# A change to a kernel

A Trainium2 kernel in Tile for eight cores. Each change is traced through the code before it is run; then its result is given, and at the end why.

## The inputs

From the reference program:

~~~python
kernel_name = 'mk_xattn_ffn_d1_seqx_r4_c6fb13'
~~~

The reference program's inputs, by name, type and shape, before any split over the cores:

~~~text
x: bfloat16 [4, 512, 256]
ctx_1024: bfloat16 [4, 1024, 256]
L0_xattn_Wq: bfloat16 [256, 256]
L0_xattn_bq: bfloat16 [256]
L0_xattn_Wo: bfloat16 [256, 256]
L0_xattn_bo: bfloat16 [256]
L0_ffn_wg1: bfloat16 [256, 64]
L0_ffn_bg1: bfloat16 [64]
L0_ffn_wg2: bfloat16 [64, 40]
L0_ffn_bg2: bfloat16 [40]
L0_ffn_We: bfloat16 [20, 256, 256]
L0_ffn_be: bfloat16 [20, 256]
~~~

## The kernel

This version passes the check below.

~~~python
from contextlib import ExitStack
import concourse.bass as bass
import concourse.tile as tile
from concourse import mybir
BF = mybir.dt.bfloat16
F32 = mybir.dt.float32
AF = mybir.ActivationFunctionType
OP = mybir.AluOpType
ET = mybir.EngineType
E = 20
def input_shard_spec():
    return {
        "x": (("core_a", "core_b"), None, None),
        "ctx_1024": (("core_a", "core_b"), None, None),
        "L0_xattn_Wq": ("hbm", None),
        "L0_xattn_bq": ("hbm",),
    }
def kernel(tc, ins, outs):
    nc = tc.nc
    ins = {k: v[tuple(slice(None) for _ in v.shape)] for k, v in ins.items()}
    x, ctx = ins["x"], ins["ctx_1024"]
    out = outs[0]
    with ExitStack() as es:
        cp = es.enter_context(tc.sbuf_pool(name="const", bufs=1))
        wp = es.enter_context(tc.sbuf_pool(name="work", bufs=2))
        pp = es.enter_context(tc.sbuf_pool(name="pexp", bufs=4))
        ps_o = es.enter_context(tc.psum_pool(name="ps_o", bufs=1))
        ps_t = es.enter_context(tc.psum_pool(name="ps_t", bufs=1))
        ps_e = es.enter_context(tc.psum_pool(name="ps_e", bufs=2))
        ps_s_stack = es.enter_context(ExitStack())
        ps_s = ps_s_stack.enter_context(tc.psum_pool(name="ps_s", bufs=2))
        es.enter_context(tc.manual_schedule(engines={ET.PE, ET.Activation, ET.DVE, ET.Pool, ET.SP}))
        V, A, P, T = nc.vector, nc.scalar, nc.gpsimd, nc.tensor
        x_sb = cp.tile([128, 4, 256], BF, name="x_sb")
        wq_sb = cp.tile([128, 256], BF, name="wq_sb")
        ctx_sb = cp.tile([128, 8, 256], BF, name="ctx_sb")
        cr = ctx[0].rearrange("(p n) d -> p n d", n=8)
        wo_sb = cp.tile([128, 2, 256], BF, name="wo_sb")
        xo_sb = cp.tile([128, 2, 256], BF, name="xo_sb")
        we_sb = cp.tile([128, E, 2, 256], BF, name="we_sb")
        wer = ins["L0_ffn_We"].rearrange("e (p k) o -> p e k o", k=2)
        bq_c = cp.tile([128, 1], BF, name="bq_c")
        bo_b = cp.tile([128, 256], BF, name="bo_b")
        wg1_sb = cp.tile([128, 2, 128], BF, name="wg1_sb")
        bg1_c = cp.tile([128, 1], BF, name="bg1_c")
        wg2_sb = cp.tile([128, E], BF, name="wg2_sb")
        bg2_b = cp.tile([128, E], BF, name="bg2_b")
        be_sb = cp.tile([128, 256], BF, name="be_sb")
        ident = cp.tile([128, 128], BF, name="ident")
        msk = cp.tile([128, 8], F32, name="msk")
        vt = cp.tile([128, 8, 8, 18], BF, name="vt")
        eps = cp.tile([128, 1], F32, name="eps")
        c128 = cp.tile([128, 128], BF, name="c128")
        gbp = [cp.tile([128, 128], BF, name=f"gbp{c}") for c in range(2)]
        A.preload_act_table_set("natural_log_exp_and_others")
        xr = x[0].rearrange("(p n) d -> p n d", n=4)
        nc.sync.dma_start(out=x_sb[:, 0:2], in_=xr[:, 0:2])
        nc.scalar.dma_start(out=x_sb[:, 2:4], in_=xr[:, 2:4])
        nc.scalar.dma_start(out=wq_sb[:], in_=ins["L0_xattn_Wq"])
        nc.sync.dma_start(out=ctx_sb[:, 0:4], in_=cr[:, 0:4])
        nc.scalar.dma_start(out=ctx_sb[:, 4:8], in_=cr[:, 4:8])
        nc.sync.dma_start(out=bq_c[:], in_=ins["L0_xattn_bq"].unsqueeze(1))
        nc.sync.dma_start(out=wo_sb[:], in_=ins["L0_xattn_Wo"].rearrange("(n p) d -> p n d", p=128))
        warm = cp.tile([128, 512], BF, name="warm")
        V.memset(warm[:], 0.0)
        V.memset(eps[:], 1e-5)
        V.memset(c128[:], 1.0 / 128)
        P.memset(ident[:], 1.0)
        P.affine_select(out=ident[:], in_=ident[:], pattern=[[1, 128]], base=0, channel_multiplier=-1,
                        compare_op=OP.is_equal, fill=0.0)
        P.memset(msk[:], 1.0)
        P.affine_select(out=msk[:], in_=msk[:], pattern=[[-16, 8]], base=0,
                        channel_multiplier=1, compare_op=OP.is_ge, fill=0.0)
        P.affine_select(out=msk[:], in_=msk[:], pattern=[[16, 8]], base=15,
                        channel_multiplier=-1, compare_op=OP.is_ge, fill=0.0)
        P.memset(vt[:, :, :, 16:18], 1.0)
        hmask = cp.tile([128, 128], BF, name="hmask")
        P.tensor_copy(out=hmask[:].rearrange("p (h e) -> p h e", e=16), in_=msk[:].unsqueeze(2).broadcast_to([128, 8, 16]))
        mhalf = cp.tile([128, 1], F32, name="mhalf")
        P.memset(mhalf[:], -0.5)
        P.memset(wg1_sb[:], 0.0)
        P.memset(wg2_sb[:], 0.0)
        P.memset(be_sb[:], 0.0)
        P.memset(bg1_c[:], 0.0)
        for c in range(2):
            P.memset(gbp[c][:], 0.0)
        nc.sync.dma_start(out=bo_b[:], in_=ins["L0_xattn_bo"].unsqueeze(0).broadcast_to([128, 256]))
        pid = nc.sync.partition_id()
        nc.sync.dma_start(out=xo_sb[:],
                          in_=x[0].rearrange("(u c p) d -> p u c d", u=2, p=128)[:, bass.ds(pid % 2, 1)])
        nc.sync.dma_start(out=wg1_sb[:, :, 0:64], in_=ins["L0_ffn_wg1"].rearrange("(p k) h -> p k h", k=2))
        nc.sync.dma_start(out=bg1_c[0:64], in_=ins["L0_ffn_bg1"].unsqueeze(1))
        nc.sync.dma_start(out=wg2_sb[0:64], in_=ins["L0_ffn_wg2"][:, 0:E])
        nc.sync.dma_start(out=bg2_b[:], in_=ins["L0_ffn_bg2"][0:E].unsqueeze(0).broadcast_to([128, E]))
        nc.sync.dma_start(out=be_sb[0:E], in_=ins["L0_ffn_be"][:, :])
        for i in range(4):
            nc.sync.dma_start(out=we_sb[:, 5 * i:5 * i + 5], in_=wer[:, 5 * i:5 * i + 5])
        pwarm = [ps_s.tile([128, 512], F32, name="s") for _ in range(2)]
        for i in range(6):
            T.matmul(pwarm[i % 2][:], warm[:, 0:128], warm[:], start=True, stop=True)
        wqT = cp.tile([128, 2, 128], BF, name="wqT")
        ctxT = cp.tile([128, 2, 1024], BF, name="ctxT")
        kT = cp.tile([128, 1024], BF, name="kT")
        bq_f = cp.tile([128, 1], F32, name="bq_f")
        bqm = cp.tile([128, 1], F32, name="bqm")
        xn = cp.tile([128, 4, 256], BF, name="xn")
        xnT = [cp.tile([128, 2, 256], BF, name=f"xnT{a}") for a in range(2)]
        qT = cp.tile([128, 512], BF, name="qT")
        qp = cp.tile([128, 8, 512], BF, name="qp")
        st = wp.tile([128, 4, 6], F32, name="st")
        mv = wp.tile([128, 4, 2], F32, name="mv")
        lnv = wp.tile([128, 4], F32, name="lnv")
        r1 = wp.tile([128, 4], F32, name="r1")
        pcs = {}
        def ctx_tp(hf):
            pc = ps_e.tile([128, 2, 512], BF, name="pe")
            for n in range(4 * hf, 4 * hf + 4):
                for k in range(2):
                    T.transpose(pc[:, k, (n % 4) * 128:(n % 4 + 1) * 128], ctx_sb[:, n, k * 128:(k + 1) * 128],
                                ident[:])
            pcs[hf] = pc
        def ctx_ev(hf):
            A.copy(out=ctxT[:, :, hf * 512:(hf + 1) * 512], in_=pcs[hf][:])
        def k_half(hf):
            pk = ps_o.tile([128, 512], F32, name="po")
            for k in range(2):
                T.matmul(pk[:], wqT[:, k], ctxT[:, k, hf * 512:(hf + 1) * 512], start=k == 0, stop=k == 1)
            A.activation(out=kT[:, hf * 512:(hf + 1) * 512], in_=pk[:], func=AF.Identity, bias=bq_f[:])
        def v_half(hf):
            pv = ps_t.tile([128, 4, 128], BF, name="pt")
            for n in range(4):
                T.transpose(pv[:, n], kT[:, (4 * hf + n) * 128:(4 * hf + n + 1) * 128], ident[:])
            V.tensor_copy(out=vt[:, 4 * hf:4 * hf + 4, :, 0:16], in_=pv[:].rearrange("p n (h e) -> p n h e", e=16))
        pt = ps_t.tile([128, 2, 128], BF, name="pt")
        for k in range(2):
            T.transpose(pt[:, k], wq_sb[:, k * 128:(k + 1) * 128], ident[:])
        A.copy(out=wqT[:], in_=pt[:])
        px = [ps_s.tile([128, 2, 256], BF, name="s") for _ in range(2)]
        for n in range(4):
            V.bn_stats(out=st[:, n], in_=x_sb[:, n])
        for n in range(4):
            V.bn_aggr(out=mv[:, n], in_=st[:, n])
        ctx_tp(0)
        A.activation(out=lnv[:], in_=mv[:, :, 1], func=AF.Ln, bias=eps[:])
        A.activation(out=r1[:], in_=lnv[:], func=AF.Exp, scale=-0.5)
        ctx_ev(0)
        V.tensor_copy(out=bq_f[:], in_=bq_c[:])
        V.tensor_tensor(out=bqm[:], in0=bq_f[:], in1=msk[:, 0:1], op=OP.mult)
        ctx_tp(1)
        ctx_ev(1)
        for n in range(4):
            V.tensor_scalar(out=xn[:, n], in0=x_sb[:, n], scalar1=mv[:, n, 0:1], scalar2=r1[:, n:n + 1],
                            op0=OP.subtract, op1=OP.mult)
            if n == 3:
                k_half(0)
            for k in range(2):
                T.transpose(px[n // 2][:, k, (n % 2) * 128:(n % 2 + 1) * 128], xn[:, n, k * 128:(k + 1) * 128],
                            ident[:])
            if n == 2:
                V.tensor_copy(out=xnT[0][:], in_=px[0][:])
        V.tensor_copy(out=xnT[1][:], in_=px[1][:])
        pq = [ps_s.tile([128, 256], F32, name="s") for _ in range(2)]
        for a in range(2):
            for k in range(2):
                T.matmul(pq[a][:], wqT[:, k], xnT[a][:, k], start=k == 0, stop=k == 1)
        V.tensor_scalar(out=qp[:, 0, 0:256], in0=pq[0][:], scalar1=bq_f[:], scalar2=msk[:, 0:1], op0=OP.add,
                        op1=OP.mult)
        A.activation(out=qp[:, 0, 256:512], in_=pq[1][:], func=AF.Identity, scale=msk[:, 0:1], bias=bqm[:])
        k_half(1)
        for a in range(2):
            V.tensor_scalar(out=qT[:, 256 * a:256 * a + 256], in0=pq[a][:], scalar1=bq_f[:], scalar2=None, op0=OP.add)
        stiles, ptiles, potiles = {}, {}, {}
        def S(u):
            h, kp = divmod(u, 4)
            s = ps_s.tile([128, 2, 512], F32, name="s")
            for g in range(2):
                kc = 2 * kp + g
                T.matmul(s[:, g], kT[:, kc * 128:(kc + 1) * 128], qp[:, h], start=True, stop=True)
            stiles[u] = s
        def EXP(u):
            p = pp.tile([128, 2, 512], BF, name="p")
            A.activation(out=p[:], in_=stiles.pop(u)[:], func=AF.Exp, scale=0.25)
            ptiles[u] = p
        def AV(u):
            h, kp = divmod(u, 4)
            if kp == 0:
                potiles[h] = ps_o.tile([128, 4, 17], F32, name="po")
            po, p = potiles[h], ptiles.pop(u)
            for g in range(2):
                for n in range(4):
                    T.matmul(po[:, n], p[:, g, n * 128:(n + 1) * 128], vt[:, 2 * kp + g, h, 0:17],
                             start=(kp == 0 and g == 0 and n == 0), stop=(kp == 3 and g == 1 and n == 3),
                             skip_group_check=True)
        att2 = cp.tile([128, 2, 9, 4, 16], BF, name="att")
        att = att2[:, 0]
        P.memset(att2[:, :, 8], 0.0)
        P.memset(att2[:, 1, 0:8], 0.0)
        sel = {}
        attT = [cp.tile([128, 2, 128], BF, name=f"attT{c}") for c in range(2)]
        def norm(h):
            po = potiles.pop(h)
            rz = wp.tile([128, 4], F32, name="rz")
            V.reciprocal(out=rz[:], in_=po[:, :, 16])
            V.tensor_tensor(out=att[:, h], in0=po[:, :, 0:16],
                            in1=rz[:].unsqueeze(2).broadcast_to([128, 4, 16]), op=OP.mult)
        def att_t(h, nh):
            pt = ps_t.tile([128, 128], BF, name="pt")
            src = att2[:].rearrange("p s h n d -> p (s h n d)")[:, bass.ds(sel["pe"] * 576 + 64 * h, 128)]
            T.transpose(pt[:], src, ident[:])
            for hh in range(nh):
                for jj in range(2):
                    src = pt[64 * hh:64 * hh + 64].rearrange("p (r a b) -> p b a r", a=2, b=2)[:, jj]
                    hl = (h + hh) % 4
                    V.tensor_copy(out=attT[h // 4][64 * jj:64 * jj + 64, :, 32 * hl:32 * hl + 32], in_=src)
        woT = cp.tile([128, 2, 256], BF, name="woT")
        bg1_f = cp.tile([128, 1], F32, name="bg1_f")
        y_bf = [cp.tile([128, 256], BF, name=f"y{c}") for c in range(2)]
        R = [dict(), dict()]
        def wo_t():
            pt = ps_t.tile([128, 2, 256], BF, name="pt")
            for a in range(2):
                for n in range(2):
                    T.transpose(pt[:, a, n * 128:(n + 1) * 128], wo_sb[:, n, 128 * a:128 * a + 128], ident[:])
            V.tensor_copy(out=woT[:], in_=pt[:])
        def late_consts():
            V.tensor_copy(out=bg1_f[:], in_=bg1_c[:])
        def pw_pre(c, pool, name):
            pw = pool.tile([128, 256], F32, name=name)
            T.matmul(pw[:], ident[:], xo_sb[:, c], start=True, stop=False, skip_group_check=True)
            T.matmul(pw[:], c128[:], bo_b[:], start=False, stop=False, skip_group_check=True)
            R[c]["pw"] = pw
        def wo(c):
            for a in range(2):
                T.matmul(R[c]["pw"][:], attT[c][:, a], woT[:, a], start=False, stop=a == 1, skip_group_check=True)
        def ln_stats(c):
            pw = R[c]["pw"]
            st2 = wp.tile([128, 6], F32, name="st2")
            mv2 = wp.tile([128, 2], F32, name="mv2")
            V.bn_stats(out=st2[:], in_=pw[:])
            V.bn_aggr(out=mv2[:], in_=st2[:])
            r2 = wp.tile([128, 1], F32, name="r2")
            if c == 0:
                ve = wp.tile([128, 1], F32, name="ve")
                V.tensor_scalar(out=ve[:], in0=mv2[:, 1:2], scalar1=1e-5, scalar2=None, op0=OP.add)
                P.tensor_tensor(out=r2[:], in0=ve[:], in1=mhalf[:], op=OP.pow)
            else:
                lv2 = wp.tile([128, 1], F32, name="lv2")
                A.activation(out=lv2[:], in_=mv2[:, 1:2], func=AF.Ln, bias=eps[:])
                A.activation(out=r2[:], in_=lv2[:], func=AF.Exp, scale=-0.5)
            R[c].update(mv=mv2, r2=r2)
        def ln_apply(c):
            xf = wp.tile([128, 256], BF, name="xf")
            V.tensor_scalar(out=xf[:], in0=R[c]["pw"][:], scalar1=R[c]["mv"][:, 0:1], scalar2=R[c]["r2"][:],
                            op0=OP.subtract, op1=OP.mult)
            R[c]["xf"] = xf
        def x1_copy(c):
            x1 = cp.tile([128, 256], F32, name=f"x1{c}")
            if c == 0:
                V.tensor_copy(out=x1[:], in_=R[c]["pw"][:])
            else:
                A.copy(out=x1[:], in_=R[c]["pw"][:])
            R[c]["x1"] = x1
        def xf_t(c):
            pt = ps_t.tile([128, 2, 128], BF, name="pt")
            xfr = R[c]["xf"][:].rearrange("p (a k) -> p k a", k=2)
            for k in range(2):
                T.transpose(pt[:, k], xfr[:, k], ident[:])
            xfT = cp.tile([128, 2, 128], BF, name=f"xfT{c}")
            V.tensor_copy(out=xfT[:], in_=pt[:])
            R[c]["xfT"] = xfT
        def h_mm(c):
            ph = ps_t.tile([128, 128], F32, name="pt")
            for k in range(2):
                T.matmul(ph[:], wg1_sb[:, k], R[c]["xfT"][:, k], start=k == 0, stop=k == 1)
            R[c]["ph"] = ph
        def gelu(c):
            gT = wp.tile([128, 128], BF, name="gT")
            A.activation(out=gT[:], in_=R[c]["ph"][:], func=AF.Gelu, bias=bg1_f[:])
            R[c]["gT"] = gT
        def logits(c):
            pl = ps_t.tile([128, E], F32, name="pt")
            T.matmul(pl[:], c128[:], bg2_b[:], start=True, stop=False)
            T.matmul(pl[:], R[c]["gT"][:], wg2_sb[:], start=False, stop=True)
            m8 = wp.tile([128, 8], F32, name="m8")
            V.max(out=m8[:], in_=pl[:])
            nm_ = wp.tile([128, 1], F32, name="nm")
            V.tensor_scalar(out=nm_[:], in0=m8[:, 0:1], scalar1=(-1.0 if c == 0 else -0.5), scalar2=None, op0=OP.mult)
            mk = wp.tile([128, E], F32, name="mk")
            V.tensor_scalar(out=mk[:], in0=pl[:], scalar1=m8[:, 1:2], scalar2=None, op0=OP.is_ge)
            R[c].update(pl=pl, m8=m8, nm=nm_, mk=mk)
        def sm_exp(c):
            ex = wp.tile([128, E], F32, name="ex")
            es_ = wp.tile([128, 1], F32, name="es")
            A.activation(out=ex[:], in_=R[c]["pl"][:], func=AF.Exp, bias=R[c]["nm"][:], accum_out=es_[:])
            R[c].update(ex=ex, es=es_)
        def sm_tanh(c):
            tn = wp.tile([128, E], F32, name="tn")
            A.activation(out=tn[:], in_=R[c]["pl"][:], func=AF.Tanh, scale=0.5, bias=R[c]["nm"][:])
            om = wp.tile([128, E], F32, name="om")
            V.tensor_scalar(out=om[:], in0=tn[:], scalar1=-1.0, scalar2=1.0, op0=OP.mult, op1=OP.add)
            V.reciprocal(out=om[:], in_=om[:])
            ex = wp.tile([128, E], F32, name="ex")
            es_ = wp.tile([128, 1], F32, name="es")
            V.scalar_tensor_tensor(out=ex[:], in0=tn[:], scalar=1.0, in1=om[:], op0=OP.add, op1=OP.mult,
                                   accum_out=es_[:])
            R[c].update(ex=ex, es=es_)
        def gates(c):
            r = R[c]
            rs = wp.tile([128, 1], F32, name="rs")
            V.reciprocal(out=rs[:], in_=r["es"][:])
            gt = wp.tile([128, E], F32, name="gt")
            V.scalar_tensor_tensor(out=gt[:], in0=r["ex"][:], scalar=rs[:], in1=r["mk"][:], op0=OP.mult, op1=OP.mult)
            r.update(gt=gt)
        def gb_copy(c):
            V.tensor_copy(out=gbp[c][:, 0:E], in_=R[c]["gt"][:])
        def gb_t(c):
            pt = ps_t.tile([128, 128], BF, name="pt")
            T.transpose(pt[:], gbp[c][:], ident[:])
            gbT = wp.tile([128, 128], BF, name="gbT")
            V.tensor_copy(out=gbT[:], in_=pt[:])
            R[c]["gbT"] = gbT
        U = [cp.tile([128, E, 256], BF, name=f"U{c}") for c in range(2)]
        acc = [cp.tile([128, 256], F32, name=f"acc{i}") for i in range(3)]
        py = {}
        def ex_mm(c, e2, pool, nm):
            pe = pool.tile([128, 512], F32, name=nm)
            for k in range(2):
                T.matmul(pe[:], R[c]["xfT"][:, k], we_sb[:, 2 * e2:2 * e2 + 2, k], start=k == 0, stop=k == 1)
            return pe
        def ev_plain(c, e2, pe, eng):
            dst = U[c][:, 2 * e2:2 * e2 + 2].rearrange("p e o -> p (e o)")
            if eng is A:
                A.copy(out=dst, in_=pe[:])
            else:
                V.tensor_copy(out=dst, in_=pe[:])
        def ev_gated(c, e2, pe):
            for j in range(2):
                e = 2 * e2 + j
                A.activation(out=U[c][:, e], in_=pe[:, 256 * j:256 * j + 256], func=AF.Copy,
                             scale=R[c]["gt"][:, e:e + 1])
        def stt(c, e, src, dst, add):
            V.scalar_tensor_tensor(out=dst, in0=src, scalar=R[c]["gt"][:, e:e + 1], in1=add, op0=OP.mult, op1=OP.add)
        def add_in(c, es_, lhs):
            for e in es_:
                T.matmul(py[c][:], lhs(e), U[c][:, e], start=False, stop=False, skip_group_check=True)
        def be_in(c):
            t = ps_o.tile([128, 256], F32, name="po")
            T.matmul(t[:], R[c]["gbT"][:], be_sb[:], start=True, stop=False, skip_group_check=True)
            py[c] = t
        first = [True, True]
        def sttA(src, e):
            i = e % 2
            if i == 1 and first[1]:
                V.tensor_scalar(out=acc[1][:], in0=src, scalar1=R[0]["gt"][:, e:e + 1], scalar2=None, op0=OP.mult)
            else:
                stt(0, e, src, acc[i][:], R[0]["x1"][:] if i == 0 and first[0] else acc[i][:])
            first[i] = False
        def exA_evac(e2):
            ev_plain(0, e2, ex_mm(0, e2, ps_e, "pe"), V)
        def exA_U(e2):
            for j in range(2):
                sttA(U[0][:, 2 * e2 + j], 2 * e2 + j)
        def exA_gated(e2):
            pe = ex_mm(0, e2, ps_e, "pe")
            for j in range(2):
                sttA(pe[:, 256 * j:256 * j + 256], 2 * e2 + j)
        def qp_mask(h):
            V.tensor_scalar(out=qp[:, h], in0=qT[:], scalar1=msk[:, h:h + 1], scalar2=None, op0=OP.mult)
        sq = cp.tile([128, 3, 512], BF, name="sq")
        nrm = cp.tile([128, 3], F32, name="nrm")
        flag = cp.tile([128, 1], mybir.dt.int32, name="flag")
        def g_sq(i):
            src = qT[:] if i == 0 else kT[:, 512 * i - 512:512 * i]
            P.tensor_tensor(out=sq[:, i], in0=src, in1=src, op=OP.mult)
            P.tensor_scalar(out=sq[:, i], in0=sq[:, i], scalar1=1e30, scalar2=None, op0=OP.min)
        def g_mm(i):
            ps = ps_e.tile([128, 512], F32, name="pe")
            T.matmul(ps[:], hmask[:], sq[:, i], start=True, stop=True)
            V.reduce_max(out=nrm[:, i:i + 1], in_=ps[:], axis=mybir.AxisListType.X)
        def g_flag():
            k2 = wp.tile([128, 1], F32, name="k2")
            V.tensor_tensor(out=k2[:], in0=nrm[:, 1:2], in1=nrm[:, 2:3], op=OP.max)
            b1 = wp.tile([128, 1], F32, name="b1")
            V.tensor_tensor(out=b1[:], in0=nrm[:, 0:1], in1=k2[:], op=OP.mult)
            V.tensor_scalar(out=b1[:], in0=b1[:], scalar1=65536.0, scalar2=None, op0=OP.is_gt)
            bad = wp.tile([128, 1], BF, name="bad")
            V.scalar_tensor_tensor(out=bad[:], in0=k2[:], scalar=1e8, in1=b1[:], op0=OP.is_gt, op1=OP.max)
            ps = ps_e.tile([128, 1], F32, name="pe")
            T.matmul(ps[:], c128[:], bad[:], start=True, stop=True)
            V.tensor_scalar(out=flag[:], in0=ps[:], scalar1=0.0, scalar2=None, op0=OP.is_gt)
        def guard():
            fl = nc.values_load(flag[0:1, 0:1], min_val=0, max_val=1,
                                skip_runtime_bounds_check_because="the flag is a comparison result, 0 or 1")
            sel["pe"] = fl
            with tc.If(fl != 0, preferred_fallthrough_block=False):
                with tc.For_i(0, 32, 1) as i:
                    mx = wp.tile([128, 2], F32, name="mx")
                    sc = [ps_e.tile([128, 512], F32, name="pe") for _ in range(2)]
                    for a in range(2):
                        T.matmul(sc[a][:], qp[:].rearrange("p h q -> p (h q)")[:, bass.ds(i * 128, 128)],
                                 kT[:, 512 * a:512 * a + 512], start=True, stop=True)
                        V.reduce_max(out=mx[:, a:a + 1], in_=sc[a][:], axis=mybir.AxisListType.X)
                    nmx = wp.tile([128, 1], F32, name="nmx")
                    V.tensor_tensor(out=nmx[:], in0=mx[:, 0:1], in1=mx[:, 1:2], op=OP.max)
                    V.tensor_scalar(out=nmx[:], in0=nmx[:], scalar1=-0.25, scalar2=None, op0=OP.mult)
                    ep = wp.tile([128, 8, 128], BF, name="ep")
                    for a in range(2):
                        A.activation(out=ep[:, 4 * a:4 * a + 4].rearrange("p c k -> p (c k)"), in_=sc[a][:],
                                     func=AF.Exp, scale=0.25, bias=nmx[:])
                    pt = ps_t.tile([128, 8, 128], BF, name="pt")
                    for kc in range(8):
                        T.transpose(pt[:, kc], ep[:, kc], ident[:])
                    eT = wp.tile([128, 8, 128], BF, name="eT")
                    V.tensor_copy(out=eT[:], in_=pt[:])
                    vh = wp.tile([128, 8, 17], BF, name="vh")
                    V.tensor_copy(out=vh[:], in_=vt[:].rearrange("p c h e -> p c (h e)")[:, :, bass.ds((i // 4) * 18, 17)])
                    o = ps_e.tile([128, 17], F32, name="pe")
                    for kc in range(8):
                        T.matmul(o[:], eT[:, kc], vh[:, kc], start=kc == 0, stop=kc == 7)
                    rz = wp.tile([128, 1], F32, name="rzs")
                    V.reciprocal(out=rz[:], in_=o[:, 16:17])
                    V.tensor_scalar(out=att2[:].rearrange("p s h n d -> p (s h n d)")[:, bass.ds(i * 16 + 576, 16)],
                                    in0=o[:, 0:16], scalar1=rz[:], scalar2=None, op0=OP.mult)
        fill = {u: [] for u in range(32)}
        pre = {u: [] for u in range(32)}
        def at(u, f, *a):
            fill[u].append(lambda: f(*a))
        for h in range(2, 8):
            at(h - 2, qp_mask, h)
        at(1, g_sq, 0)
        at(1, g_sq, 1)
        at(1, g_sq, 2)
        at(3, wo_t)
        at(4, g_mm, 0)
        at(5, g_mm, 1)
        at(6, g_mm, 2)
        at(7, g_flag)
        at(5, late_consts)
        at(13, guard)
        at(14, att_t, 0, 2)
        at(16, att_t, 2, 2)
        at(17, pw_pre, 0, ps_t, "pt")
        at(18, wo, 0)
        at(18, ln_stats, 0)
        at(18, ln_apply, 0)
        at(18, x1_copy, 0)
        at(20, xf_t, 0)
        pre[21].append(lambda: h_mm(0))
        at(21, lambda: A.preload_act_table_set("gelu_and_others"))
        at(21, gelu, 0)
        at(21, lambda: A.preload_act_table_set("natural_log_exp_and_others"))
        at(21, exA_evac, 0)
        at(21, exA_evac, 1)
        at(21, logits, 0)
        at(21, exA_evac, 2)
        at(21, exA_evac, 3)
        at(22, sm_exp, 0)
        at(22, gates, 0)
        at(22, gb_copy, 0)
        at(23, gb_t, 0)
        at(23, exA_gated, 4)
        at(24, exA_U, 0)
        at(24, att_t, 4, 2)
        at(25, exA_gated, 5)
        at(26, exA_U, 1)
        at(27, exA_gated, 6)
        at(28, att_t, 6, 1)
        at(28, exA_U, 2)
        at(29, exA_gated, 7)
        S(0)
        v_half(0)
        S(1)
        v_half(1)
        qp_mask(1)
        for u in range(32):
            EXP(u)
            for f in pre[u]:
                f()
            if u + 2 < 32:
                S(u + 2)
            AV(u)
            if u % 4 == 3:
                norm(u // 4)
            for f in fill[u]:
                f()
        ps_s_stack.close()
        ps_w = es.enter_context(tc.psum_pool(name="ps_w", bufs=1, reuse_waits="tile"))
        ps_x = es.enter_context(tc.psum_pool(name="ps_x", bufs=3, reuse_waits="tile"))
        p8 = ex_mm(0, 8, ps_e, "pe")
        ev_gated(0, 8, p8)
        p9 = ex_mm(0, 9, ps_e, "pe")
        ev_gated(0, 9, p9)
        pw_pre(1, ps_w, "pw")
        att_t(7, 1)
        sttA(U[0][:, 6], 6)
        wo(1)
        ln_stats(1)
        A.preload_act_table_set("gelu_and_others")
        sttA(U[0][:, 7], 7)
        ln_apply(1)
        x1_copy(1)
        be_in(0)
        add_in(0, range(16, 20), lambda e: ident[:])
        xf_t(1)
        h_mm(1)
        gelu(1)
        B = {}
        def mmB(e2, pool=None):
            B[e2] = ex_mm(1, e2, pool or ps_x, "pe" if pool else "px")
        V.tensor_tensor(out=acc[2][:], in0=acc[0][:], in1=acc[1][:], op=OP.add)
        mmB(0)
        ev_plain(1, 0, B[0], A)
        logits(1)
        mmB(1)
        sm_tanh(1)
        ev_plain(1, 1, B[1], A)
        V.tensor_tensor(out=y_bf[0][:], in0=acc[2][:], in1=py[0][:], op=OP.add)
        mmB(2)
        ev_plain(1, 2, B[2], A)
        mmB(3, ps_e)
        ev_plain(1, 3, B[3], A)
        mmB(4, ps_e)
        gates(1)
        gb_copy(1)
        ev_gated(1, 4, B[4])
        mmB(5)
        ev_gated(1, 5, B[5])
        mmB(6)
        D = cp.tile([128, 8, 128], BF, name="D")
        for e in range(8):
            V.tensor_scalar(out=D[:, e], in0=ident[:], scalar1=R[1]["gt"][:, e:e + 1], scalar2=None, op0=OP.mult)
        accB = cp.tile([128, 256], F32, name="accB")
        def sttB(e2):
            for j in range(2):
                e = 2 * e2 + j
                stt(1, e, B[e2][:, 256 * j:256 * j + 256], accB[:], R[1]["x1"][:] if e == 12 else accB[:])
        mmB(7)
        ev_gated(1, 7, B[7])
        gb_t(1)
        sttB(6)
        mmB(8)
        sttB(8)
        mmB(9, ps_e)
        ev_gated(1, 9, B[9])
        be_in(1)
        add_in(1, range(0, 8), lambda e: D[:, e])
        add_in(1, (8, 9, 10, 11, 14, 15, 18, 19), lambda e: ident[:])
        V.tensor_tensor(out=y_bf[1][:], in0=accB[:], in1=py[1][:], op=OP.add)
        ev = cp.tile([128, 2, 8, 256], BF, name="ev")
        ov = out[:, :, :].rearrange("b s d -> (b s) d").rearrange("(r n p) d -> p n r d", r=8, p=128)
        with tc.collective(replica_groups=[list(range(8))], shared_outs=[ev[:]], sems=2) as cc:
            for c in range(2):
                cc.remote_dma_broadcast_einops(ev[:, c], y_bf[c][:], remote_sem=cc.sems[c], repeat="R p f -> S p R f")
            for c in range(2):
                cc.wait_inc(cc.sems[c], 16, acquire=[ev[:, c]])
                nc.sync.dma_start(out=ov[:, c], in_=ev[:, c])
~~~

## The check

Each version is built for the chip and then run in the instruction-level simulator with its race detector on. The run must end, and the outputs must be finite and agree with the reference within bounds. A version can fail by a data race, a semaphore race, a deadlock, NaN or inf, wrong values, a read of memory that it has not written, or a refusal by the build. The simulator fills memory that was never written with NaN and refuses most reads of bytes that still belong to an earlier tile. Tile gives a tile its slot at its first write; tiles of one tag take their slots in the order in which the code first writes them, while other ready work may be reordered; a deadlock over slots is found when the kernel is built.

## Change 1, to the kernel above

~~~diff
--- before.py
+++ after.py
@@ -1,3 +1,4 @@
+import math
 from contextlib import ExitStack
 import concourse.bass as bass
 import concourse.tile as tile
@@ -170,6 +171,11 @@
         for a in range(2):
             V.tensor_scalar(out=qT[:, 256 * a:256 * a + 256], in0=pq[a][:], scalar1=bq_f[:], scalar2=None, op0=OP.add)
         stiles, ptiles, potiles = {}, {}, {}
+        OFF = {1, 2, 3, 4, 5}
+        ebase = cp.tile([128, 1], F32, name="ebase")
+        P.memset(ebase[:], math.exp(0.25))
+        units = [u for u in range(32) if not (u // 4 in OFF and u % 4 == 3)]
+        hp = es.enter_context(tc.sbuf_pool(name="half", bufs=3))
         def S(u):
             h, kp = divmod(u, 4)
             s = ps_s.tile([128, 2, 512], F32, name="s")
@@ -181,6 +187,19 @@
             p = pp.tile([128, 2, 512], BF, name="p")
             A.activation(out=p[:], in_=stiles.pop(u)[:], func=AF.Exp, scale=0.25)
             ptiles[u] = p
+        def S_half(h, kc):
+            s = ps_e.tile([128, 512], F32, name="pe")
+            T.matmul(s[:], kT[:, kc * 128:(kc + 1) * 128], qp[:, h], start=True, stop=True)
+            sc = hp.tile([128, 512], F32, name="sc")
+            V.tensor_copy(out=sc[:], in_=s[:])
+            p = hp.tile([128, 512], BF, name="ph")
+            P.tensor_tensor(out=p[:], in0=ebase[:].broadcast_to([128, 512]), in1=sc[:], op=OP.pow)
+            ptiles[h, kc] = p
+        def AV_half(h, kc):
+            po, p = potiles[h], ptiles.pop((h, kc))
+            for n in range(4):
+                T.matmul(po[:, n], p[:, n * 128:(n + 1) * 128], vt[:, kc, h, 0:17],
+                         start=False, stop=kc == 7 and n == 3, skip_group_check=True)
         def AV(u):
             h, kp = divmod(u, 4)
             if kp == 0:
@@ -371,10 +390,10 @@
         flag = cp.tile([128, 1], mybir.dt.int32, name="flag")
         def g_sq(i):
             src = qT[:] if i == 0 else kT[:, 512 * i - 512:512 * i]
-            P.tensor_tensor(out=sq[:, i], in0=src, in1=src, op=OP.mult)
-            P.tensor_scalar(out=sq[:, i], in0=sq[:, i], scalar1=1e30, scalar2=None, op0=OP.min)
+            V.tensor_scalar(out=sq[:, i], in0=src, scalar1=1e9, scalar2=-1e9, op0=OP.min, op1=OP.max)
+            V.tensor_tensor(out=sq[:, i], in0=sq[:, i], in1=sq[:, i], op=OP.mult)
         def g_mm(i):
-            ps = ps_e.tile([128, 512], F32, name="pe")
+            ps = ps_t.tile([128, 512], F32, name="pt")
             T.matmul(ps[:], hmask[:], sq[:, i], start=True, stop=True)
             V.reduce_max(out=nrm[:, i:i + 1], in_=ps[:], axis=mybir.AxisListType.X)
         def g_flag():
@@ -383,10 +402,12 @@
             b1 = wp.tile([128, 1], F32, name="b1")
             V.tensor_tensor(out=b1[:], in0=nrm[:, 0:1], in1=k2[:], op=OP.mult)
             V.tensor_scalar(out=b1[:], in0=b1[:], scalar1=65536.0, scalar2=None, op0=OP.is_gt)
-            bad = wp.tile([128, 1], BF, name="bad")
+            bad = cp.tile([128, 1], BF, name="bad")
             V.scalar_tensor_tensor(out=bad[:], in0=k2[:], scalar=1e8, in1=b1[:], op0=OP.is_gt, op1=OP.max)
-            ps = ps_e.tile([128, 1], F32, name="pe")
-            T.matmul(ps[:], c128[:], bad[:], start=True, stop=True)
+            R[0]["bad"] = bad
+        def g_flag2():
+            ps = ps_t.tile([128, 1], F32, name="pt")
+            T.matmul(ps[:], c128[:], R[0]["bad"][:], start=True, stop=True)
             V.tensor_scalar(out=flag[:], in0=ps[:], scalar1=0.0, scalar2=None, op0=OP.is_gt)
         def guard():
             fl = nc.values_load(flag[0:1, 0:1], min_val=0, max_val=1,
@@ -425,16 +446,24 @@
         pre = {u: [] for u in range(32)}
         def at(u, f, *a):
             fill[u].append(lambda: f(*a))
-        for h in range(2, 8):
-            at(h - 2, qp_mask, h)
-        at(1, g_sq, 0)
-        at(1, g_sq, 1)
-        at(1, g_sq, 2)
+        for h in sorted(OFF):
+            at(4 * h - 4, S_half, h, 6)
+            at(4 * h - 3, S_half, h, 7)
+        at(1, qp_mask, 2)
+        at(2, qp_mask, 3)
+        at(4, g_sq, 0)
+        at(4, g_mm, 0)
+        at(5, g_sq, 1)
+        at(6, g_mm, 1)
+        at(6, g_sq, 2)
+        at(7, g_mm, 2)
+        at(7, qp_mask, 4)
+        at(8, g_flag)
+        at(8, qp_mask, 5)
+        at(9, qp_mask, 6)
+        at(10, g_flag2)
+        at(10, qp_mask, 7)
         at(3, wo_t)
-        at(4, g_mm, 0)
-        at(5, g_mm, 1)
-        at(6, g_mm, 2)
-        at(7, g_flag)
         at(5, late_consts)
         at(13, guard)
         at(14, att_t, 0, 2)
@@ -472,17 +501,25 @@
         S(1)
         v_half(1)
         qp_mask(1)
-        for u in range(32):
+        for i, u in enumerate(units):
             EXP(u)
             for f in pre[u]:
                 f()
-            if u + 2 < 32:
-                S(u + 2)
+            if i + 2 < len(units):
+                S(units[i + 2])
             AV(u)
-            if u % 4 == 3:
-                norm(u // 4)
+            h, kp = divmod(u, 4)
+            if h in OFF and kp == 2:
+                AV_half(h, 6)
+                AV_half(h, 7)
+                norm(h)
+            elif kp == 3:
+                norm(h)
             for f in fill[u]:
                 f()
+            if h in OFF and kp == 2:
+                for f in pre[u + 1] + fill[u + 1]:
+                    f()
         ps_s_stack.close()
         ps_w = es.enter_context(tc.psum_pool(name="ps_w", bufs=1, reuse_waits="tile"))
         ps_x = es.enter_context(tc.psum_pool(name="ps_x", bufs=3, reuse_waits="tile"))
~~~

### Trace

1. The diff, hunk by hunk.
 - `import math`.
 - `OFF = {1,..,5}`, `ebase` [128,1] F32 set by Pool, `units` (32 minus u = 7, 11, 15, 19, 23, so 27), and SBUF pool `half`, `bufs=3`.
 - `S_half`: a `ps_e` "pe" bank, then tag "sc" (F32, 2 KiB), then tag "ph" (BF, 1 KiB). `AV_half`: reads "ph", accumulates into `po`.
 - `g_sq` moves from Pool to DVE; `g_mm` moves from "pe" to "pt"; `g_flag` splits, `bad` goes to pool `const`, and `g_flag2` uses "pt".
 - The schedule of fills is rewritten, with `S_half(h,6)` at 4h-4 and `S_half(h,7)` at 4h-3.
 - The main loop runs over `units`; `AV_half` and `norm` follow kp == 2, and the fills of u+1 run there too.

2. Space. Pool `half` takes 3 × (2048 + 1024) = 9216 bytes per partition. The large tiles (`we_sb` 20480, `U` 40960 at most counted generously, `ev` 8192, `qp` 8192, the rest a few KiB each) stay far under the roughly 208 KiB usable. PSUM: `ps_o` 1, `ps_t` 1, `ps_e` 2, `ps_s` 2 × 2 banks, 8 in all, unchanged. `g_mm`'s [128,512] F32 is exactly one bank of `ps_t`. No space refusal follows.

3. Is each operand legal? `P.tensor_tensor(out=p, in0=ebase..., in1=sc, op=OP.pow)` has only SBUF operands, and `V.tensor_copy(out=sc[:], in_=s[:])` does the evacuation, which GpSimd could not do. Pool already used `OP.pow` in `ln_stats`. The value is (e^0.25)^s = exp(0.25 s), matching `scale=0.25`. The write of `ebase` precedes every `S_half` in code.

4. Are the `qp` columns ready? `S_half(1,·)` at 0 and 1 uses `qp[:,1]`, from `qp_mask(1)` before the loop. `S_half(2,6)` at 4 follows `qp_mask(2)` at 1. `S_half(3,6)` at 8 follows the mask at 2. `S_half(4,6)` at 12 follows the mask at 7, whose fill runs during unit 6. `S_half(5,6)` at 16 follows the mask at 8. `S(8)` is issued at u = 5 (units 5, 6, 8), after mask 2. `qp_mask(7)` at 10 precedes the guard, which reads all of `qp`. Closed.

5. Does the accumulation in `po` cover every key chunk once? For h = 1: `AV(4)` starts the bank, then `AV(5)`, `AV(6)` cover chunks 0–5, then `AV_half(1,6)` and `AV_half(1,7)` with `start=False`, then `norm(1)`. Matmuls on TensorE start and complete in program order, and only the first has start. The last, kc 7 and n 3, has stop. All eight chunks are present.

6. Do fills at skipped units run? For u = 6, `for f in pre[u + 1] + fill[u + 1]` runs 7; likewise 11, 15, 19, 23. `pre[21]` belongs to unit 21, kp 1, which is present. `sel["pe"]` is set at 13, before `att_t` at 14. `flag` is written at 10. Closed.

7. Slots of "ph", `bufs=3`. Is a fourth tile asked for while three are live? First-write order: (1,6) at 0, (1,7) at 1, (2,6) at 4, (2,7) at 5. The fourth takes the slot of (1,6), read last by `AV_half(1,6)` at u = 6, which stands later in the code. Pool's `pow` for (2,7) must therefore wait on a later PE matmul. Does this form a cycle here? PE between u = 5 and `AV_half(1,6)` needs `S(8)` and `S(9)` (DVE masks, `ps_s` slots from EXP), the matmul of `S_half(2,7)`, AV operands from ScalarE, and (1,6) itself, written by Pool long before. For its slot, DVE's "sc" copy for (2,7) needs only `pow(1,6)` done. Nothing there needs `pow(2,7)`, so PE can run ahead and free the slot. No deadlock at this trip.

8. Next trip: (3,6) at 8 takes the slot of (1,7), freed at u = 6. (3,7) at 9 takes the slot of (2,6), freed by `AV_half(2,6)` at u = 10, again later in the code but with only straight-line PE work between. Pool waits and PE proceeds. Closed likewise.

9. Third trip: (4,6) at 12 takes the slot of (2,7), freed at u = 10. (4,7) at 13 is the eighth tile and takes the slot of the fifth, (3,6). That slot is freed by `AV_half(3,6)`, which runs at unit 14 (h = 3, kp = 2). What lies between? `fill[13]` holds, in order of the `at` calls, `S_half(4,7)` and then `guard`. `guard` opens `with tc.If(fl != 0, ...)` and inside it `with tc.For_i(0, 32, 1)`. An `If` is scheduled as one unit, and instructions outside cannot be interleaved with those inside, nor, with all five engines listed in `manual_schedule` as here, moved across it.

10. So `P.tensor_tensor(out=p[:]...)` for (4,7) must be placed before the `If`, while `AV_half(3,6)` on PE must be placed after it. The `pow` waits for a release behind the `If`; the `If` waits for the work before it, including the `pow`; the release waits for the `If`. This is a cycle through the slot. Could per-engine branches let PE slip past while Pool hangs back? On the taken path `For_i`'s back edge is an all-engine barrier by default, so PE would wait in the loop for Pool, and Pool would wait ahead of it for PE. The `If` is also a scheduling unit, and all five engines are listed in `manual_schedule`. The cycle stands whatever value the flag has, since it lies in the placing of instructions.

11. Do other tags carry the same pattern over the guard? "sc" for (4,7) takes the slot of (3,6)'s "sc", released by `pow(3,6)`, before the guard. "pe" of `S_half(4,7)` is released by its DVE copy, before the guard. `s` tiles in flight at 13 are the two of `S(14)` and `S(16)`, with no further allocation before the `If`. "p" has four slots. Only "ph" crosses.

12. Forecast: the operands, arithmetic and order of masks hold. The fault met first is the slot of "ph": three buffers, four live tiles at u = 13, with the releasing read behind the guard's `If`. It does not depend on timing, and the build's scheduling should find it as a deadlock over slots.

Verdict before the run: it deadlocks (chance of passing: 8 in 100).

### Result

The version deadlocked.

~~~text
concourse.bass_interp.DeadlockException: Deadlock detected!
Tile ph_580 (needed by I-581, InstTensorTensor from kernel.py::196) is waiting for a slot of tag 'ph' (without tag= or offset=, a tile's tag is its name) of pool 'half' (bufs=3); all of that tag's slots are held by ph_485, ph_512, ph_561.
If the tiles on a line above must be live at the same time, raise bufs= for their tag or give some of them another tag.
Core 0, ins I-583, InstTensorLoad from kernel.py::413 deadlocked waiting for instruction I-581, InstTensorTensor from kernel.py::196 to start in instruction I-583
Core 0, ins I-589, BassTileConditionalBlock from kernel.py::416 deadlocked waiting for instruction I-583, InstTensorLoad from kernel.py::413 to start in instruction I-589
Core 0, ins I-641, InstActivation from kernel.py::188 deadlocked waiting for instruction I-589, BassTileConditionalBlock from kernel.py::416 to start in instruction I-641
Core 0, ins I-643, InstMatmult from kernel.py::184 deadlocked waiting for instruction I-589, BassTileConditionalBlock from kernel.py::416 to start in instruction I-643
Core 0, ins I-644, InstMatmult from kernel.py::184 deadlocked waiting for instruction I-643, InstMatmult from kernel.py::184 to start in instruction I-644
Core 0, ins I-645, InstMatmult from kernel.py::210 deadlocked waiting for instruction I-641, InstActivation from kernel.py::188 to complete in instruction I-645
Core 0, ins I-645, InstMatmult from kernel.py::210 deadlocked waiting for instruction I-644, InstMatmult from kernel.py::184 to start in instruction I-645
Core 0, ins I-646, InstMatmult from kernel.py::210 deadlocked waiting for instruction I-641, InstActivation from kernel.py::188 to complete in instruction I-646
Core 0, ins I-646, InstMatmult from kernel.py::210 deadlocked waiting for instruction I-645, InstMatmult from kernel.py::210 to start in instruction I-646
Core 0, ins I-647, InstMatmult from kernel.py::210 deadlocked waiting for instruction I-64
~~~

## Trying a fix

Steps 9 and 10 found it: `ph_580` (I-581) is their (4,7), and holders `ph_485`, `ph_512`, `ph_561` are (3,6), (3,7), (4,6). I-583, the flag load, waits for I-581; the conditional I-589 waits for I-583. A repair must supply a fourth "ph" slot.

~~~diff
--- before.py
+++ after.py
@@ -176,5 +176,5 @@
         P.memset(ebase[:], math.exp(0.25))
         units = [u for u in range(32) if not (u // 4 in OFF and u % 4 == 3)]
-        hp = es.enter_context(tc.sbuf_pool(name="half", bufs=3))
+        hp = es.enter_context(tc.sbuf_pool(name="half", bufs=4))
         def S(u):
             h, kp = divmod(u, 4)
~~~

With four slots, (4,7) takes the slot of (2,7), whose last reader stands at unit 10, before the guard. Each later "ph" tile likewise reuses one read two heads earlier, so every reuse points back in the code. Pool `half` grows from 9216 to 12288 bytes per partition, well within SBUF. The remaining risk is a second fault hidden so far, such as the values of `OP.pow` or a refusal; the trace's reading makes that unlikely. Chance of passing: 86 in 100.

The patched version passed the check.

The run confirms that a fourth slot ends the deadlock and that no second fault hid behind it for the check; the patched version was not run on a chip. The patch cures the fault and adds no order. It keeps all of change 1 and gives up 3072 bytes per partition, since "sc" gains a slot too. A fourth slot is not the only repair, although the paragraph above the patch says that a repair must supply one. Calling `S_half(4, 7)` right after the guard, still before its use at unit 18, should also break the cycle, because the `If` would then no longer wait for the new tile; that was not run.

## Why change 1 failed

The rule comes from the message, in which a tile waits while all its tag's slots are held, together with the `If` being scheduled as one unit and all five engines being listed in `manual_schedule`: a slot's releasing read may not then stand behind a block that itself waits for the new tile. Before the change no "ph" existed, and each "p" tile was read by `AV(u)` in the unit that wrote it, before that unit's fills and so before `guard`.

On a chip. The build stops while the instructions are being ordered, so no program exists and nothing reaches a chip.

The trace in hindsight. The forecast was right. Step 9 decided it, by running the slots to the eighth "ph" tile and finding its releasing read behind the guard; step 10 closed the cycle. The message adds that the wait passes through the flag load ahead of the `If`, which step 10 named only as work before it. The barrier argument about the taken path in step 10 was not run and is not needed. The patched version's pass bears out steps 4 to 6 for the simulator, since only `bufs` changed. It does not test steps 7, 8 and 11, which count three slots, because `bufs=4` gives both "ph" and "sc" a fourth. For those the failing build speaks: the only tile that its message shows waiting for a slot is the eighth of "ph", and no other tag is named.

To carry over. When tiles are produced ahead of their use in a rotating pool, count the live tiles of the tag at each conditional block: where `manual_schedule` lists all five engines, the read that frees the slot a new tile needs must stand before the block if the block waits for that tile's first write, as it does here through the flag load.
